# A change to a kernel

A Trainium2 kernel in raw Bass. Each change is traced through the code before it is run; then its result is given, and at the end why.

## The inputs

The reference program's inputs, by name, type and shape:

~~~text
L0_attn_x: float32 [4, 512, 128]
L0_attn_norm1_w: float32 [128]
L0_attn_norm2_w: float32 [128]
L0_attn_in_proj_w: float32 [640, 128]
L0_attn_out_proj_w: float32 [128, 128]
L0_attn_fc_w: float32 [512, 128]
L0_attn_proj_w: float32 [128, 512]
L0_ffn_w_up: float32 [512, 128]
L0_ffn_w_down: float32 [128, 512]
L1_attn_q_heads: float32 [128, 128]
L1_attn_k_heads: float32 [128, 128]
L1_attn_v_heads: float32 [128, 128]
L1_attn_output_proj: float32 [128, 128]
L1_ffn_router_w: float32 [128, 8]
L1_ffn_w1: float32 [8, 128, 512]
L1_ffn_b1: float32 [8, 512]
L1_ffn_w2: float32 [8, 512, 128]
L1_ffn_b2: float32 [8, 128]
L1_ffn_sw1: float32 [128, 512]
L1_ffn_sb1: float32 [512]
L1_ffn_sw2: float32 [512, 128]
L1_ffn_sb2: float32 [128]
L2_attn_W_qkv: float32 [128, 384]
L2_attn_b_qkv: float32 [384]
L2_attn_W_proj: float32 [128, 128]
L2_attn_b_proj: float32 [128]
L2_ffn_Win: float32 [128, 64]
L2_ffn_bin_: float32 [64]
L2_ffn_W1: float32 [64, 16]
L2_ffn_b1: float32 [64, 16]
L2_ffn_W2: float32 [64, 16]
L2_ffn_b2: float32 [64]
L2_ffn_Wout: float32 [64, 128]
L2_ffn_bout: float32 [128]
L3_attn_w_qkv: float32 [128, 384]
L3_attn_w_out: float32 [128, 128]
L3_attn_b_out: float32 [128]
L3_attn_void_q: float32 [1, 16, 1, 8]
L3_attn_void_k: float32 [1, 16, 1, 8]
L3_attn_void_v: float32 [1, 16, 1, 8]
L3_attn_attention_trace: float32 [16, 1, 1]
L3_attn_temperature_factor: float32 [16, 1, 1]
L3_ffn_ln_gamma: float32 [128]
L3_ffn_ln_beta: float32 [128]
L3_ffn_router_w: float32 [8, 128]
L3_ffn_gate_up_w: float32 [8, 512, 128]
L3_ffn_down_w: float32 [8, 128, 256]
~~~

## The kernel

This version passes the check below. Parts that the changes do not touch are left out, as marked.

~~~python
from contextlib import ExitStack
import numpy as np
import concourse.bass as bass
from concourse import mybir
F32 = mybir.dt.float32
BF16 = mybir.dt.bfloat16
U32 = mybir.dt.uint32
I32 = mybir.dt.int32
ALU = mybir.AluOpType
ACT = mybir.ActivationFunctionType
AX = mybir.AxisListType
P = 128
D = 128
B, S = 4, 512
NT = B * S // P
CT = S // P
H, HD = 16, 8
G, R = 4, 4
E = 8
SCAN = 64
CAP = 640
ROW = D + 1
NOWHERE = 4 * B * S
ET = CAP // P
HALF = CAP // 2
SLOTS = E * CAP
ROW3 = D + 2
PARTS3 = 2
TOKENS3 = B * S // PARTS3
TILES = 2 * NT // PARTS3 + E - 1
# ... lines 31 to 41 stand in the diff
GATE_SLOTS = {82: 2, 84: 4, 85: 4, 86: 4, 87: 4, 88: 5, 90: 3, 91: 4, 92: 4, 93: 4, 94: 4, 115: 2, 117: 4, 118: 4, 119: 4, 120: 4, 121: 5, 123: 1, 124: 5}
POS_SLOTS, SHARE_SLOTS, EXP_SLOTS = {90: 0, 123: 1}, {92: 0, 124: 1}, {83: 0, 116: 1}
GROUP1 = [range(0, 8), range(8, 12), range(12, 16)]
INSIDE1_SLOTS = {"tr": 39, "out": 41, "st": 42, "ln": 45, "r.tr": 47, "lg": 49}
GATE1_SLOTS = {82: 4, 84: 4, 85: 4, 86: 4, 87: 5, 89: 4, 90: 4, 91: 4, 115: 2, 117: 4, 118: 4, 119: 4, 120: 5, 122: 4, 123: 4, 124: 4}
EXP1_SLOTS, POS1_SLOTS, GATE1_FROM = {83: 0, 116: 1}, {89: 0, 122: 1}, {0: 0, 115: 1}
FIRST1_SLOTS = {**{93 + j: [j] for j in range(8)}, **{125 + j: [8 + j] for j in range(4)}}
SECOND1_SLOTS = {**{105 + j: [j] for j in range(8)}, 132: [8, 9], 133: [10, 11]}
# ... lines 50 to 60 stand in the diff
BEHIND_TILES = {20: range(0, 3), 21: range(3, 6), 22: range(6, 8)}
RES = float(1.0 / np.sqrt(2.0))
EPS32 = float(np.finfo(np.float32).eps)
NEG = -1.0e30
NCOMBO = 72
NLIN = 9
# ... lines 67 to 69 left out
WHOLE = B
# ... lines 71 to 77 left out
NORM_V = "{0}.bn {0}.mv {0}.ln"
# ... lines 79 to 82 left out
VECTOR_STEPS = words(" ".join([
# ... lines 84 to 88 left out
    "o3.tot o3.bn o3.mv r3.lg o3.ln",
    "e.first e.tot", NORM_V.format("e")]))
SCALAR_STEPS = words(" ".join([
    "m.sq m.xT m.k m.a m.g m.v m.qq m.lnq m.rq m.sq2 m.xT2", numbered("m.h", 4), "t.xT", numbered("t.h", 4), "t.hh",
    "p1.xT p1.q p1.k o1.xT r1.xT", numbered("sh.h", 4), EXPERTS_A, "p2.xT p2.q p2.k",
    "o2.xT ch.xT", numbered("ch.h", NJ), "p3.xT p3.q p3.k o3.xT r3.ln r3.xT r3.row"]))
# ... lines 95 to 102 left out
CHOICES = ("{0}max {0}sub {0}sum {0}rcp {0}prob {0}amax {0}aeq {0}arank {0}abest {0}apick {0}not {0}rest {0}bmax {0}beq {0}brank {0}bbest {0}bpick "
           "{0}one {0}two {0}k1 {0}at1 {0}p2 {0}s2 {0}own1 {0}slot1 {0}to1 {0}k2 {0}at2 {0}own2 {0}slot2 {0}to2")
GATES = " ".join(["{0}max {0}sub {0}sum {0}eps {0}rcp {0}prob {0}clip", PICK.format("{0}a"), "{0}m1 {0}rest", PICK.format("{0}b"),
                  "{0}both {0}m2 {0}s0 {0}s1 {0}at{1} {0}o0 {0}o1 {0}d0 {0}d1 {0}to"])
TILE_STEPS = "{0}n {0}le {0}to {0}ge {0}e {0}expert {0}w {0}own {0}skip {0}at {0}row"
# ... lines 108 to 113 left out
SCALAR_WHOLE = words("q0.exp q1.exp x2 q2.exp vk.t vk.w g0.exp g1.exp g2.exp")
# ... lines 115 to 117 left out
LAYER0_SCALAR = words("sq xT k a g v q hm sq2 xT2 h0 h1 h2 h3 t.xT t.h0 t.h1 t.h2 t.h3 p.xT p.q p.k")
LAYER0_VECTOR = words("ss xn decay memory y x1 ss2 xn2 tot ln t.xn ssp t.tot t.ln split values")
# ... lines 120 to 126 left out
COMBINE_VECTOR, COMBINE_VECTOR_TURNS = words("tot ln split values"), "010313021201RR3RRRRRRRR32RRR2R"
COMBINE_GPSIMD, COMBINE_GPSIMD_TURNS = words("rs"), "R0RR132RRRRRRR"
LAYER2_TENSOR, LAYER2_TENSOR_TURNS = words("o.tr o.out c.tr c.s c.out p.tr p.qk p.v p.vs"), "13103202110302312020101310021RR2R3RRRR2R3RRR3R32RR"
LAYER2_SCALAR, LAYER2_SCALAR_TURNS = words("o.xT c.xT h0 h1 h2 h3 h4 h5 h6 h7 p.xT p.q p.k"), "1302111111101301020030000232222222333330310011222333"
LAYER2_VECTOR, LAYER2_VECTOR_TURNS = words("o.tot o.ln c.tot c.ln split values scores"), "1310203211002021310103RRRRRR2R2RRR3R323RRR"
# ... lines 132 to 135 left out
    def __init__(self, sem, engine, chunk_steps, whole_steps, last_only=()):
# ... lines 137 to 140 left out
    def did(self, c, name):
        assert self.order[c][self.count[c]] == name, (c, name, self.order[c][self.count[c]])
        self.count[c] += 1
        return self.sems[c], 1
# ... lines 145 to 147 left out
    at, ramp = [0] * B, -LEAD
# ... lines 149 to 157 left out
def build_program(nc, args, out):
    ctx = ExitStack()
    with ctx:
# ... lines 161 to 164 left out
        V = Steps(sem, "vector", VECTOR_STEPS, VECTOR_WHOLE, words("x1.y0 x1.y1 x1.y2"))
# ... lines 166 to 168 left out
        vec, act, pool, pe, sp = nc.vector, nc.scalar, nc.gpsimd, nc.tensor, nc.sync
# ... lines 170 to 172 left out
        VPAD = sb("VPAD", [P, UNITS * CT * R * 32])
        W0 = sb("W0", [P, 3584])
        PS = ctx.enter_context(nc.psum_tensor("PS", [P, 8, 512], F32))
        def view(base, at, shape, dt=F32, parts=P):
# ... lines 177 to 184 left out
        def bank(i):
            return PS[:, i, :]
# ... lines 187 to 219 left out
        OQ = [view(arena, slot_at[s], [R, S], BF16) for s in range(NB)]
        OK = [view(arena, slot_at[s] + 1024, [R, S], BF16) for s in range(NB)]
# ... lines 222 to 224 left out
        MQ = [view(arena, max_at[s], [S], BF16) for s in range(NB)]
        MK = [view(arena, max_at[s] + 256, [S], BF16) for s in range(NB)]
        PB = view(arena, lanes[2].big, [2, R, S])
        VP = view(VPAD, 0, [UNITS, CT, R * 32]).rearrange("p u j (r d) -> p u j r d", r=R)
        W1E = view(VPAD, 0, [E, 512])
        W2E = view(VPAD, 4096, [E, 4, D])
        WE3 = view(VPAD, 0, [E * 768])
        x3 = [view(arena, lanes[3].big + 1024 + ROW3 * i, [ROW3]) for i in range(NTILE)]
        xT3 = [view(arena, lanes[0].tiles + ROW3 * NTILE + P * i, [P]) for i in range(4)]
        gate3, h3 = ([view(arena, lanes[1].tiles + n + 256 * i, [256]) for i in range(4)] for n in (0, 1024))
        hT3 = [view(arena, lanes[2].tiles + 256 * i, [256]) for i in range(4)]
        y3 = [view(arena, lanes[3].big + 2304 + D * i, [D]) for i in range(NBACK)]
# ... lines 237 to 248 left out
        cst["ident"], cst["headmean"] = sb("c_ident", [P, P])[:], sb("c_headmean", [P, P])[:]
        bf = {n: sb("b_" + n, [P, P], BF16) for n in ("ident",) + masks}
        ident = cst["ident"]
# ... lines 252 to 276 left out
        rw3, lng = sb("rw3", [P, E]), sb("lng", [P, 2])
# ... lines 278 to 281 left out
        counts, expert, begin = sb("counts", [P, E, 16]), sb("expert", [P, TILES]), sb("begin", [P, TILES])
        ahead, own3 = sb("ahead", [P, TILES, E]), sb("own3", [P, TILES, E])
        expert_at, row_at = sb("expert_at", [P, PARTS3 * TILES], I32), sb("row_at", [P, PARTS3 * TILES], I32)
# ... lines 285 to 301 left out
        tile_in, returned3 = [sem(f"tile_in{i}") for i in range(NTILE)], [sem(f"returned3_{i}") for i in range(NBACK)]
        turned3, multiplied3, back_turned3, summed3 = (sem(n) for n in ("turned3", "multiplied3", "back_turned3", "summed3"))
        copied3, gated3, stored3, silu3, hidden3, named3 = (
            sem(n) for n in ("copied3", "gated3", "stored3", "silu3", "hidden3", "named3"))
# ... lines 306 to 395 left out
        def sync_program():
# ... lines 397 to 556 left out
            def rows_behind(part, experts):
                sp.wait_ge(*V.at(WHOLE, f"t{part}.tail"))
                for e in experts:
                    at = nc.values_load(tail_at[0:1, part * E + e:part * E + e + 1], engines=[mybir.EngineType.SP], min_val=0, max_val=SLOTS3 - P,
                                        skip_runtime_bounds_check_because="a count is at most the tokens of the part")
                    load(zeroed3[part], slots3[bass.ds(at, P)], zeros[:])
            rows_behind(0, range(E))
            for t in range(ALL3):
# ... lines 565 to 576 left out
                at = nc.values_load(row_at[0:1, t:t + 1], engines=[mybir.EngineType.SP], min_val=0, max_val=SLOTS3 - P,
                                    skip_runtime_bounds_check_because="the row is clamped to the last tile of the table")
# ... lines 579 to 587 left out
        def tensor_program():
# ... lines 589 to 592 left out
            def product(c, b, w, x, name):
                pe.matmul(bank(b), w, x, start=True, stop=True).then_inc(*T.did(c, name))
            def token_major(c, b, lhs, rhs, nf, name):
                for j in range(CT):
                    for f in range(nf):
                        mm = pe.matmul(PS[:, b, j * D:(j + 1) * D], lhs(f, j), rhs(f), start=(f == 0), stop=(f == nf - 1))
                mm.then_inc(*T.did(c, name))
# ... lines 600 to 622 left out
            def layer0(slot):
                pe.wait_ge(ident_in, 16)
                for step, c in taken(LAYER0_TENSOR, LAYER0_TENSOR_TURNS):
# ... lines 626 to 673 left out
                    elif step == "pr":
                        pe.wait_ge(*A.at(c, "m.h3"))
# ... lines 676 to 689 left out
                    elif step == "dn":
                        pe.wait_ge(*A.at(c, "t.h3"))
                        token_major(c, L.A, lambda f, j: L.hT[:, f, j * P:(j + 1) * P], lambda f: w_dn[:, f, :], 4, "t.dn")
                    elif step == "sum":
                        pe.wait_ge(*PO.at(c, "t.s1"))
                        for j in range(CT):
                            mm = pe.matmul(PS[:, L.B, j:j + 1], L.hsq[:, 0, j * P:(j + 1) * P], ones[:, 0:1], start=True, stop=True)
                        mm.then_inc(*T.did(c, "t.sum"))
# ... lines 698 to 705 left out
            def attention(a):
# ... lines 707 to 721 left out
                def maxima(job):
# ... lines 723 to 729 left out
                    for i in range(2):
                        rows = slice(32 * (2 * rp + i), 32 * (2 * rp + i) + 32)
                        mm = pe.matmul(PS[:, b + i, 0:nk], MQ[s][rows, qt * P:(qt + 1) * P], MK[s][rows, 0:nk], start=True, stop=True)
                    if o["qk"]:
                        for i in range(2):
                            mm = pe.matmul(PS[:, b + i, qt * P:(qt + 1) * P], bf["ident"][:], bf[o["qk"]][:],
                                           start=False, stop=True, skip_group_check=True)
                    mm.then_inc(ring_filled, 1)
# ... lines 738 to 742 left out
                def scores(job):
# ... lines 744 to 754 left out
                    for i in range(2):
                        r, b = 2 * rp + i, score_bank(score_use[a, job] + i)
                        mm = pe.matmul(PS[:, b, q0:S], OK[s][:, r, kt * P:(kt + 1) * P], OQ[s][:, r, q0:S],
                                       start=True, stop=True)
                        if o["kq"]:
                            mm = pe.matmul(PS[:, b, kt * P:(kt + 1) * P], bf["ident"][:], bf[o["kq"]][:],
                                           start=False, stop=True, skip_group_check=True)
                        mm.then_inc(scored, 1)
                def values(block):
# ... lines 764 to 770 left out
                    for r in range(R):
                        mm = pe.matmul(PS[32 * r:32 * r + 32, 7, q0:S], VP[:, u, kt, r, :], PB[:, kt % 2, r, q0:S],
                                       start=(kt == 0), stop=True, skip_group_check=True)
                    mm.then_inc(valued, 1)
                def output(u):
                    b = ring_banks("output", u)
                    pe.wait_ge(evacuated, a * UNITS + u + 1)
                    for j in range(CT):
                        mm = pe.transpose(PS[:, b, j * P:(j + 1) * P], oT[:, j * P:(j + 1) * P], ident)
                    mm.then_inc(ring_filled, 1)
# ... lines 781 to 797 left out
            def inside1(t):
# ... lines 799 to 805 left out
                elif step == "r.tr":
                    pe.wait_ge(*V.at(c, "o1.ln"))
# ... lines 808 to 818 left out
            def places1(g):
                tiles, n = GROUP1[g], len(GROUP1[g])
                first, second, count = places_of(g)
                for pos, M in ((first, M1b), (second, M2b)):
                    mm = pe.matmul(pos, bf["tri"][:], M[:, tiles.start:tiles.stop], start=True, stop=True)
                    for j in range(tiles.stop - 1):
                        i = max(j - tiles.start + 1, 0)
                        mm = pe.matmul(pos[:, i:n], onesb[:], M[:, j:j + 1].broadcast_to([P, n - i, E]), start=False, stop=True, skip_group_check=True)
                for j in range(tiles.stop):
                    mm = pe.matmul(count, onesb[:], M1b[:, j], start=(j == 0), stop=(j == tiles.stop - 1))
                return mm
            def inside3(t):
# ... lines 831 to 837 left out
                elif step == "r.tr":
                    pe.wait_ge(*A.at(c, "r3.ln"))
# ... lines 840 to 852 left out
            def turn3(b, src):
                for j in range(CT):
                    mm = pe.transpose(PS[:, b, j * P:(j + 1) * P], src[:, j, :], ident)
                return mm
            def out3(c, b, w):
                for j in range(CT):
                    mm = pe.matmul(PS[:, b, j * D:(j + 1) * D], lanes[c].xT[:, j * P:(j + 1) * P], w, start=True, stop=True)
                return mm
            def logits3(c, b, w):
                for j in range(CT):
                    mm = pe.matmul(PS[:, b, j * E:(j + 1) * E], lanes[c].xT[:, j * P:(j + 1) * P], w[:], start=True, stop=True)
                return mm
            def after_attention1():
                pe.wait_ge(shared_in, 32)
                pe.wait_ge(*ring_freed[ring_use[0, "output", UNITS - 1]])
                for name in words(AFTER1_TENSOR):
# ... lines 869 to 874 left out
                    elif step == "r.tr":
                        pe.wait_ge(*V.at(c, "o1.ln"))
# ... lines 877 to 894 left out
                    else:
                        pe.wait_ge(*A.at(c, "sh.h3"))
# ... lines 897 to 928 left out
            def expert1_tile(e, j):
# ... lines 930 to 934 left out
                for f in range(4):
                    mm = pe.matmul(expert1_out(e, j), lanes[k].eh[:, f, j * P:(j + 1) * P], W2E[:, e, f, :], start=(f == 0), stop=(f == 3))
                if j == 4:
                    mm.then_inc(*T.did(k, f"x{r}.o4"))
                elif j == 3:
                    mm.then_inc(*T.did(k, f"x{r}.o"))
                elif e == E - 1:
                    mm.then_inc(*T.did(k, f"x{r}.o{j}"))
            def void_weights():
                pe.wait_ge(l3w_in, 16 * 2)
                pe.transpose(PS[:, 6, 0:D], w3qkv[:, 0:D], ident).then_inc(*T.did(WHOLE, "vk.t"))
# ... lines 946 to 948 left out
            def void_scores(c):
                L = lanes[c]
                pe.wait_ge(*A.at(c, "p3.k"))
                for j in range(CT):
                    mm = pe.matmul(PS[:, L.A, j * H:(j + 1) * H], L.xT[:, j * P:(j + 1) * P], vkw[:], start=True, stop=True)
                mm.then_inc(*T.did(c, "p3.vs"))
            def combine_and_prep(slot):
# ... lines 956 to 960 left out
                for step, c in taken(COMBINE_TENSOR, COMBINE_TENSOR_TURNS):
# ... lines 962 to 964 left out
                    if step == "tr":
                        turned_input(c, "p2", "cb.ln")
# ... lines 967 to 973 left out
            def layer2(slot):
                for step, c in taken(LAYER2_TENSOR, LAYER2_TENSOR_TURNS):
# ... lines 976 to 985 left out
                    elif step == "c.tr":
                        pe.wait_ge(*V.at(c, "o2.ln"))
# ... lines 988 to 994 left out
                    elif step == "p.tr":
                        turned_input(c, "p3", "ch.ln")
# ... lines 997 to 1002 left out
            def places3(g):
                tiles, first = GROUP3[g], GROUP_PART[g] * NT // 2
                n = len(tiles)
                pos = PS[:, counts_bank(g), 0:n * E + E].rearrange("p (j e) -> p j e", e=E)
                mm = pe.matmul(pos[:, 0:n], bf["tri"][:], M1b[:, tiles.start:tiles.stop], start=True, stop=True)
                for j in range(first, tiles.stop - 1):
                    i = max(j - tiles.start + 1, 0)
                    mm = pe.matmul(pos[:, i:n], onesb[:], M1b[:, j:j + 1].broadcast_to([P, n - i, E]),
                                   start=False, stop=True, skip_group_check=True)
                for j in range(first, tiles.stop if g != 1 else first):
                    mm = pe.matmul(pos[:, n], onesb[:], M1b[:, j], start=(j == first), stop=(j == tiles.stop - 1))
                return mm
            def last_chunk3(step):
# ... lines 1016 to 1021 left out
                elif step == "r.tr":
                    pe.wait_ge(*A.at(c, "r3.ln"))
                    turn3(b, lanes[c].rows[:, 0, :, 0:D]).then_inc(*T.did(c, "r3.tr"))
                elif step == "lg":
                    pe.wait_ge(*A.at(c, "r3.xT"))
                    logits3(c, b, rw3).then_inc(*T.did(c, "r3.lg"))
                elif step == "pos2":
# ... lines 1029 to 1069 stand in the diff
                        mm.then_inc(back_turned3, 1)
                    if beat in TAIL_TENSOR:
                        last_chunk3(TAIL_TENSOR[beat])
            attend = [attention(a) for a in range(3)]
            layer0(attend[0])
            for t in rest(LAYER0_TENSOR_TURNS):
                attend[0](t)
            after_attention1()
            experts1()
# ... lines 1079 to 1086 left out
        def scalar_program():
            def evacuate(c, tag, b, dst, name=None):
                act.wait_ge(*T.at(c, tag))
                act.copy(dst, bank(b)).then_inc(*A.did(c, name))
            def activated(c, tag, b, dst, func, name, **kw):
                act.wait_ge(*T.at(c, tag))
                act.activation(dst, bank(b), func, **kw).then_inc(*A.did(c, name))
            def blank_rows(a, c):
                act.wait_ge(*PO.at(WHOLE, "zeros"))
                act.wait_ge(*(T.at(c, "t.sum"), V.at(c, "cb.tot"), T.at(c, "ch.out"))[a])
                act.copy(view(arena, lanes[c].big, [2 * R * S]), zeros[:, 0:1].broadcast_to([P, 2 * R * S])).then_inc(blanked[c], 1)
            def operand(c, tag, n, scale, bias):
# ... lines 1099 to 1101 left out
                act.activation(L.parts[:, n, 0, :], bank(b), ACT.Identity, scale=scale, bias=bias)
                act.activation(L.pair[:, n, :], bank(b), ACT.Identity, scale=scale, bias=bias).then_inc(*A.did(c, f"{tag}.{part}"))
            def layer0():
                act.dma_start(w_in, args["L0_attn_in_proj_w"]).then_inc(win_in, 16)
                act.dma_start(n1[:], args["L0_attn_norm1_w"]).then_inc(win_in, 16)
                act.dma_start(ident, args["c_ident"]).then_inc(ident_in, 16)
                act.wait_ge(*PO.at(WHOLE, "eps"))
                for step, c in taken(LAYER0_SCALAR, LAYER0_SCALAR_TURNS):
                    L = lanes[c]
                    M = L.tmp
# ... lines 1112 to 1135 left out
                    elif step in ("h0", "h1", "h2", "h3"):
# ... lines 1137 to 1140 left out
                    elif step in ("t.h0", "t.h1", "t.h2", "t.h3"):
                        n = int(step[3])
                        activated(c, f"t.u{n}", (L.A, L.B)[n % 2], L.hT[:, n, :], ACT.Gelu, f"t.h{n}")
                        if n == 3:
                            act.wait_ge(*A.at(c, "t.h3"))
# ... lines 1146 to 1154 left out
            def attention(a):
# ... lines 1156 to 1172 left out
                def evacuation(u):
# ... lines 1174 to 1176 left out
                    act.copy(oT, bank(7)).then_inc(evacuated, 1)
# ... lines 1178 to 1188 left out
            def inside1(t):
                step, c = inside(0, t)
                if step in ("tr", "r.tr"):
                    use = ring_use[0, step, c]
                    act.wait_ge(ring_filled, use + 1)
                    act.copy(lanes[c].xT, bank(2 * (use % 2))).then_inc(*A.did(c, "o1.xT" if step == "tr" else "r1.xT"))
                if t in EXP1_SLOTS:
                    exponential1(EXP1_SLOTS[t])
            def exponential1(g):
                act.wait_ge(*V.at(WHOLE, f"q{g}.sub"))
                group = LG[:, GROUP1[g].start:GROUP1[g].stop]
                act.activation(group, group, ACT.Exp).then_inc(*A.did(WHOLE, f"q{g}.exp"))
            def inside3(t):
                step, c = inside(2, t)
                if step in ("tr", "r.tr"):
                    use = ring_use[2, step, c]
                    act.wait_ge(ring_filled, use + 1)
                    if step == "tr":
                        act.copy(lanes[c].xT, bank(2 * (use % 2))).then_inc(*A.did(c, "o3.xT"))
                    else:
                        act.activation(lanes[c].xT, bank(2 * (use % 2)), ACT.Identity, scale=lng[:, 0:1], bias=lng[:, 1:2]).then_inc(*A.did(c, "r3.xT"))
                elif step == "r.ln":
                    row3(c)
                elif step == "row":
                    act.copy(lanes[c].rows[:, 1, :, 0:D], lanes[c].rows[:, 0, :, 0:D]).then_inc(*A.did(c, "r3.row"))
                if t in EXP_SLOTS:
                    exponential3(EXP_SLOTS[t])
            def row3(c):
# ... lines 1217 to 1221 left out
                t.then_inc(*A.did(c, "r3.ln"))
            def after_attention1():
                act.wait_ge(moe_in, 16 * 4)
                for name in words(AFTER1_SCALAR):
# ... lines 1226 to 1233 left out
                    elif step == "row":
                        act.wait_ge(*V.at(c, "o1.ln"))
                        for j in range(CT):
                            t = act.copy(X2[j][:, 0:D], L.X[:, j, :])
# ... lines 1238 to 1259 left out
            def expert1_turned(e):
# ... lines 1261 to 1263 left out
                act.copy(L.exT[:, 0:512], bank(L.A)).then_inc(*A.did(k, f"x{r}.xT"))
                act.copy(L.exT[:, 512:CAP], PS[:, L.B, 0:CAP - 512]).then_inc(*A.did(k, f"x{r}.xT4"))
# ... lines 1266 to 1272 left out
            def void_weights():
                act.wait_ge(*T.at(WHOLE, "vk.t"))
                act.copy(turned_wq[:], PS[:, 6, 0:D]).then_inc(*A.did(WHOLE, "vk.t"))
                act.wait_ge(*T.at(WHOLE, "vk.w"))
                act.copy(vkw[:], PS[:, 6, D:D + H]).then_inc(*A.did(WHOLE, "vk.w"))
# ... lines 1278 to 1310 left out
            def exponential3(g):
                act.wait_ge(*V.at(WHOLE, f"g{g}.sub"))
                group = LG[:, GROUP3[g].start:GROUP3[g].stop]
                act.activation(group, group, ACT.Exp).then_inc(*A.did(WHOLE, f"g{g}.exp"))
            def last_chunk3(step):
# ... lines 1316 to 1318 left out
                elif step == "r.xT":
                    activated(c, "r3.tr", L.A, L.xT, ACT.Identity, "r3.xT", scale=lng[:, 0:1], bias=lng[:, 1:2])
                elif step == "row":
                    act.copy(L.rows[:, 1, :, 0:D], L.rows[:, 0, :, 0:D]).then_inc(*A.did(c, "r3.row"))
                elif step == "r.ln":
                    row3(c)
# ... lines 1325 to 1341 stand in the diff
                        act.copy(hT3[t % 4], PS[:, 2 * (t % 3), P:3 * P]).then_inc(gated3, 1)
            layer0()
            attention(0)
            after_attention1()
            experts1()
            combine_and_prep()
            attention(1)
            layer2()
            attention(2)
            experts3()
        def vector_program():
# ... lines 1353 to 1356 left out
            def statistics(c, src, tag):
# ... lines 1358 to 1365 left out
            def normalised(c, src, dst, tag):
# ... lines 1367 to 1370 left out
                t.then_inc(*V.did(c, tag + ".ln"))
# ... lines 1372 to 1379 left out
            def head_values(c, tag, bias=None):
                L = lanes[c]
                vec.wait_ge(*T.at(c, tag + ".v"))
                for j in range(CT):
                    o = VP[:, c * G:(c + 1) * G, j, :, 0:HD]
                    i = chunk_of(L.B)[:, j, :].rearrange("p (g r d) -> p g r d", g=G, r=R)
                    if bias is None:
# ... lines 1387 to 1404 left out
            def layer0(slot):
                vec.wait_ge(*PO.at(WHOLE, "heads"))
                for step, c in taken(LAYER0_VECTOR, LAYER0_VECTOR_TURNS):
# ... lines 1408 to 1411 left out
                    M = L.tmp
                    first = M["heads"].rearrange("p (c s) -> p c s", s=SCAN)[:, :, 0:1]
# ... lines 1414 to 1421 left out
                    elif step == "decay":
# ... lines 1423 to 1425 left out
                        vec.tensor_scalar(M["clamped"], M["a"], 0.6, 0.9995, ALU.max, ALU.min).then_inc(*V.did(c, "m.cl"))
                        vec.wait_ge(*V.at(c, "m.cl"))
                        vec.tensor_copy(M["cut"], M["clamped"]).then_inc(*V.did(c, "m.cut"))
                        vec.tensor_copy(first, M["clamped"].rearrange("p (c s) -> p c s", s=SCAN)[:, :, 0:1]).then_inc(*V.did(c, "m.heads"))
# ... lines 1430 to 1435 left out
                    elif step == "memory":
# ... lines 1437 to 1441 left out
                        vec.tensor_tensor_scan(M["cut"], M["clamped"], M["u"], 0.0, ALU.mult, ALU.add).then_inc(*V.did(c, "m.mem"))
                    elif step == "y":
                        vec.wait_ge(*A.at(c, "m.rq"))
                        vec.tensor_tensor(M["q"], bank(L.B), M["q"], ALU.mult).then_inc(*V.did(c, "m.qn"))
# ... lines 1446 to 1471 left out
                    elif step == "t.xn":
                        vec.wait_ge(*PO.at(c, "t.rs"))
                        vec.wait_ge(*V.at(c, "m.ln"))
# ... lines 1475 to 1613 left out
            def choices1(g):
                tag, n, own = f"q{g}.", len(GROUP1[g]), slice(GROUP1[g].start, GROUP1[g].stop)
                lg, m1, m2, other, m = LG[:, own], M1[:, own], M2[:, own], G2[:, 0:n], mk[:, 0:n]
                over_all = m.unsqueeze(2).broadcast_to([P, n, E])
                if g == 0:
                    vec.wait_ge(const_in, 16 * 3)
                    vec.tensor_scalar(slot_row[:, 0], rank[:], -float(CAP), float(CAP * E - 2 * SLOTS), ALU.mult, ALU.add).then_inc(*V.did(WHOLE, "row1"))
# ... lines 1621 to 1631 left out
                vec.wait_ge(*A.at(WHOLE, tag + "exp"))
# ... lines 1633 to 1649 left out
                vec.tensor_copy(M1b[:, own], m1).then_inc(*V.did(WHOLE, tag + "one"))
                yield
                vec.tensor_copy(M2b[:, own], m2).then_inc(*V.did(WHOLE, tag + "two"))
# ... lines 1653 to 1657 left out
                first, second, count = places_of(g)
                p2, k2 = P2[:, own], K2[:, 0:n]
                vec.scalar_tensor_tensor(m1, first, float(CAP), m1, ALU.is_lt, ALU.mult).then_inc(*V.did(WHOLE, tag + "k1"))
                yield
                vec.tensor_tensor(other, first, slot_row[:, 0].unsqueeze(1).broadcast_to([P, n, E]), ALU.add).then_inc(*V.did(WHOLE, tag + "at1"))
# ... lines 1663 to 1675 left out
                vec.tensor_scalar(scatter_to[:, 0, own], slot[:, 0:n], 2.0 * SLOTS, None, ALU.add).then_inc(*V.did(WHOLE, tag + "to1"))
                yield
                vec.scalar_tensor_tensor(k2, k2, float(CAP), m2, ALU.is_lt, ALU.mult).then_inc(*V.did(WHOLE, tag + "k2"))
# ... lines 1679 to 1688 left out
                vec.tensor_scalar(scatter_to[:, 1, own], kept[:, 0:n], 2.0 * SLOTS, None, ALU.add).then_inc(*V.did(WHOLE, tag + "to2"))
# ... lines 1690 to 1705 left out
            def shares1():
                vec.wait_ge(*V.at(WHOLE, "total"))
                vec.scalar_tensor_tensor(M2[:], P2[:], float(CAP), M2[:], ALU.is_lt, ALU.mult).then_inc(*V.did(WHOLE, "mask2"))
# ... lines 1709 to 1846 left out
            def gates3(g):
# ... lines 1848 to 1858 left out
                vec.wait_ge(*A.at(WHOLE, tag + "exp"))
# ... lines 1860 to 1882 left out
                vec.tensor_tensor(M1b[:, j0:j0 + n], m1, m2, ALU.add).then_inc(*V.did(WHOLE, tag + "both"))
# ... lines 1884 to 1899 left out
                vec.tensor_tensor(rest2, pos, base3[:, part].unsqueeze(1).broadcast_to([P, n, E]), ALU.add).then_inc(*V.did(WHOLE, tag + "at"))
# ... lines 1901 to 1918 left out
                vec.tensor_copy(to3[:, :, j0:j0 + n], place3[:, :, j0:j0 + n]).then_inc(*V.did(WHOLE, tag + "to"))
                yield
            def tiles3(part):
                tag, own = f"t{part}.", slice(part * TILES, (part + 1) * TILES)
                every = [P, TILES, E]
# ... lines 1924 to 1930 left out
                vec.tensor_reduce(passed[:], ahead[:, 0:E], AX.X, ALU.add).then_inc(*V.did(WHOLE, tag + "to"))
                yield
                vec.wait_ge(*V.at(WHOLE, tag + "to"))
                vec.tensor_tensor(ahead[:], tile3[:, 0].unsqueeze(2).broadcast_to(every), passed[:].unsqueeze(1).broadcast_to(every), ALU.is_ge
                                  ).then_inc(*V.did(WHOLE, tag + "ge"))
                yield
                vec.wait_ge(*V.at(WHOLE, tag + "ge"))
# ... lines 1938 to 1944 stand in the diff
                vec.wait_ge(*V.at(WHOLE, tag + "w"))
                vec.tensor_tensor(own3[:], ahead[:], weigh[:].unsqueeze(1).broadcast_to(every), ALU.mult).then_inc(*V.did(WHOLE, tag + "own"))
                yield
                vec.wait_ge(*V.at(WHOLE, tag + "own"))
                vec.tensor_reduce(begin[:], own3[:], AX.X, ALU.add).then_inc(*V.did(WHOLE, tag + "skip"))
                yield
                vec.wait_ge(*V.at(WHOLE, tag + "skip"))
                vec.tensor_tensor(begin[:], begin[:], tile3[:, 1 + part], ALU.add).then_inc(*V.did(WHOLE, tag + "at"))
                yield
                vec.wait_ge(*V.at(WHOLE, tag + "at"))
                vec.tensor_scalar(row_at[:, own], begin[:], float(SLOTS3 - P), None, ALU.min).then_inc(*V.did(WHOLE, tag + "row"))
# ... lines 1956 to 1961 left out
            def last_chunk3(step):
                c, L = 3, lanes[3]
                if step == "tot":
# ... lines 1965 to 1967 left out
                    statistics(c, L.tot, "o3")
# ... lines 1969 to 1971 left out
            def end_step(c, step):
                L = lanes[c]
                if step == "first":
                    vec.wait_ge(found3[c], 32)
                    vec.scalar_tensor_tensor(L.tot, L.X, 2.0, L.found[:, 0], ALU.mult, ALU.add).then_inc(*V.did(c, "e.first"))
                elif step == "tot":
                    vec.wait_ge(*V.at(c, "e.first"))
                    vec.tensor_tensor(L.tot, L.tot, L.found[:, 1], ALU.add).then_inc(*V.did(c, "e.tot"))
                elif step == "statistics":
                    vec.wait_ge(*V.at(c, "e.tot"))
                    statistics(c, L.tot, "e")
# ... lines 1983 to 2004 stand in the diff
                        vec.tensor_copy(y3[t % NBACK], PS[:, 7, t % 4 * D:t % 4 * D + D]).then_inc(stored3, 1)
                    if beat in TAIL_VECTOR:
                        last_chunk3(TAIL_VECTOR[beat])
                    g, steps = TAIL_GATES.get(beat, (0, 0))
                    for n in range(steps):
                        next(gates[g])
                    if beat in TAIL_NORMS:
                        c = TAIL_NORMS[beat]
                        normalised(c, lanes[c].tot, lanes[c].X, "o3")
                    if beat in END_BEATS:
                        end_step(*END_BEATS[beat])
                assert [next(g, None) for g in gates] == [None] * len(GROUP3)
                left = range(2, B)
                for c in left:
                    for step in ("first", "tot", "statistics"):
                        end_step(c, step)
                    if c > left.start:
                        end_step(c - 1, "normalised")
                end_step(B - 1, "normalised")
# ... lines 2024 to 2041 left out
        def gpsimd_program():
# ... lines 2043 to 2148 left out
            def second_ids1(g):
                own = slice(GROUP1[g].start, GROUP1[g].stop)
                pool.wait_ge(scattered[g], 16 * len(GROUP1[g]))
                pool.tensor_copy(X[:, own, D], token_rows[:, 1, own]).then_inc(*PO.did(WHOLE, f"ids1_{g}"))
            def second1(j, row):
# ... lines 2154 to 2157 left out
                pool.indirect_dma_start(slots_x, bass.IndirectOffsetOnAxis(ap=scatter_to[:, 1, j:j + 1], axis=0),
                                        row, None, bounds_check=SLOTS - 1, oob_is_err=False).then_inc(scattered[g], 16)
# ... lines 2160 to 2169 left out
            def after_attention1():
                norm(3, "o1")
                pool.wait_ge(*V.at(3, "o1.ln"))
# ... lines 2173 to 2180 left out
            def experts1():
                for r in range(2):
                    for k in range(B):
                        pool.wait_ge(expert_x[k], 16 * (r + 1))
                        pool.tensor_scalar(lanes[k].back[:, r], lanes[k].ex[:, :, D], 1.0, float(NOWHERE), ALU.mult, ALU.add
                                           ).then_inc(*PO.did(k, f"x{r}.id"))
                    for k in range(B):
                        pool.wait_ge(*PO.at(k, f"x{r}.id"))
                        for j in range(ET):
                            pool.wait_ge(*V.at(k, f"x{r}.y4" if (r, k) < (1, B - 1) else ("x1.y0", "x1.y1", "x1.y2", "x1.y", "x1.y4")[j]))
                            pool.indirect_dma_start(rows_y, bass.IndirectOffsetOnAxis(ap=lanes[k].back[:, r, j:j + 1], axis=0),
# ... lines 2192 to 2198 left out
            def layer2(slot):
# ... lines 2200 to 2202 left out
                for step, c in taken(LAYER2_GPSIMD, LAYER2_GPSIMD_TURNS):
# ... lines 2204 to 2208 left out
                    elif step == "c.xb":
                        pool.wait_ge(*V.at(c, "o2.ln"))
# ... lines 2211 to 2230 left out
            def scatter3(i):
                j, n = i // 2, i % 2
                c, g = j // CT, [j in tiles for tiles in GROUP3].index(True)
                if i % (2 * CT) == 0:
                    pool.wait_ge(*PO.at(c, "r3.sh"))
                    pool.wait_ge(*A.at(c, "r3.row"))
                    pool.wait_ge(*V.at(WHOLE, f"g{g}.to"))
                pool.indirect_dma_start(slots3, bass.IndirectOffsetOnAxis(ap=to3[:, n, j:j + 1], axis=0), lanes[c].rows[:, n, j % CT, :], None,
                                        bounds_check=SLOTS3 - 1, oob_is_err=False).then_inc(scattered3[g], 16)
            def inside3(t):
                step, c = inside(2, t)
                if t in BIAS_SLOTS:
                    pool.wait_ge(*V.at(BIAS_SLOTS[t], "p3.low"))
                    biased(BIAS_SLOTS[t], "o3", b3o)
                if step == "st":
                    roots3(c)
                if t in SHARE_SLOTS:
                    shares3(SHARE_SLOTS[t])
# ... lines 2249 to 2260 stand in the diff
                    norm(END_TILES[t], "e")
                pool.wait_ge(named3, t + 1)
                pool.wait_ge(stored3, t + 1)
# ... lines 2264 to 2285 stand in the diff
            def attention(a):
                o = ATT[a]
                def max_rows(u):
                    k = a * UNITS + u
                    if o["void"]:
                        pool.wait_ge(void_low, u + 1)
# ... lines 2292 to 2321 left out
                def slot(t):
                    job = max_job(t)
                    if job is not None and job % 8 == 7:
                        max_rows(job // 8)
                    if turned_unit(t) is not None:
                        row_of_maxima(turned_unit(t))
                    if o["void"] and exp_job(t) is not None and t % 8 == 4:
# ... lines 2329 to 2353 left out
def layout(x):
# ... lines 2355 to 2422 left out
    for s in range(3):
        own, behind = pos // P == s, pos // P > s
# ... lines 2425 to 2430 left out
    for s in range(4):
        own, behind = pos // P == s, pos // P > s
# ... lines 2433 to 2450 left out
~~~

## The check

Each version is built for the chip and then run in the instruction-level simulator with its race detector on. The run must end, and the outputs must be finite and agree with the reference within bounds. A version can fail by a data race, a semaphore race, a deadlock, NaN or inf, wrong values, a read of memory that it has not written, or a refusal by the build. The simulator fills memory that was never written with NaN and refuses most reads of bytes that still belong to an earlier tile.

## Change 1, to the kernel above

~~~diff
--- before.py
+++ after.py
@@ -31,11 +31,11 @@
 PLACES3 = TOKENS3 + P
 SLOTS3 = PARTS3 * E * PLACES3 + P
 ALL3 = PARTS3 * TILES
-END_BEATS = {39: (0, "first"), 40: (0, "tot"), 41: (0, "statistics"), 43: (0, "normalised"),
-             44: (1, "first"), 45: (1, "tot"), 46: (1, "statistics"), 48: (1, "normalised")}
+END_BEATS = {40: (0, "first"), 41: (0, "tot"), 42: (0, "statistics"), 44: (0, "normalised"),
+             45: (1, "first"), 46: (1, "tot"), 47: (1, "statistics"), 49: (1, "normalised")}
 END_TILES = {39: 0, 44: 1}
 NTILE, NBACK = 8, 16
-AHEAD3 = 4
+WIDE3 = 6 * D
 INSIDE = 3
 INSIDE_SLOTS = {"tr": 39, "out": 41, "st": 42, "r.ln": 45, "r.tr": 47, "lg": 49, "row": 50}
 BIAS_SLOTS = {20: 0, 52: 1, 84: 2, 116: 3}
@@ -50,11 +50,11 @@
 IDS1_SLOTS = {104: 0, 131: 1}
 AFTER1_TENSOR = "3.tr 0.f01 3.out 1.f01 0.f2 0.f3 2.f01 3.r.tr 1.f2 1.f3 0.sum 3.lg 2.f2 2.f3 1.sum 3.pos 2.sum 3.f01 3.f2 3.f3 3.sum"
 AFTER1_SCALAR = "3.xT 0.h0 0.h1 1.h0 1.h1 0.h2 0.h3 2.h0 2.h1 3.r.xT 3.row 1.h2 1.h3 2.h2 3.exp 2.h3 3.h0 3.h1 3.h2 3.h3"
-TAIL_TENSOR = {0: "tr", 1: "out", 4: "r.tr", 5: "lg", 9: "pos2"}
-TAIL_SCALAR = {0: "xT", 3: "r.ln", 4: "r.xT", 6: "exp", 8: "row"}
-TAIL_VECTOR = {1: "tot", 5: "lg"}
-TAIL_NORMS = {14: 3, 15: 0, 17: 1, 19: 2}
-TAIL_GATES = {5: (2, 2), 6: (2, 6), 7: (2, 6), 8: (2, 6), 9: (2, 3), 10: (2, 8), 11: (2, 5), 12: (2, 6)}
+TAIL_TENSOR = {0: "tr", 1: "out", 5: "r.tr", 6: "lg", 10: "pos2"}
+TAIL_SCALAR = {0: "xT", 5: "r.ln", 6: "r.xT", 8: "exp", 10: "row"}
+TAIL_VECTOR = {1: "tot", 6: "lg"}
+TAIL_NORMS = {15: 3, 16: 0, 18: 1, 20: 2}
+TAIL_GATES = {6: (2, 2), 7: (2, 6), 8: (2, 6), 9: (2, 6), 10: (2, 3), 11: (2, 8), 12: (2, 5), 13: (2, 6)}
 TAIL_SCATTERS = {8: 2}
 GROUP3 = [range(0, 8), range(8, 12), range(12, 16)]
 GROUP_PART = [0, 1, 1]
@@ -1029,41 +1029,41 @@
                     pe.wait_ge(*V.at(WHOLE, "g2.both"))
                     places3(2).then_inc(*T.did(WHOLE, "g2.pos"))
             def experts3():
-                def expert_of(t):
+                def weights_of(t):
                     if t % TILES == 0:
                         pe.wait_ge(*V.at(WHOLE, f"t{t // TILES}.row"))
-                    return nc.values_load(expert_at[0:1, t:t + 1], engines=[mybir.EngineType.PE], min_val=0, max_val=E - 1,
-                                          skip_runtime_bounds_check_because="the expert is clamped to the last one")
+                    at = nc.values_load(expert_at[0:1, t:t + 1], engines=[mybir.EngineType.PE], min_val=0, max_val=(E - 1) * WIDE3,
+                                        skip_runtime_bounds_check_because="the expert is clamped to the last one")
+                    return WE3[:, bass.ds(at, WIDE3)]
                 pe.wait_ge(ffn3_in, 16 * 2 * E)
                 pe.wait_ge(*ring_freed[-1])
-                experts = {0: expert_of(0)}
-                for beat in range(ALL3 + 3):
-                    if 1 <= beat <= ALL3:
-                        t = beat - 1
+                weights = {}
+                for beat in range(ALL3 + 4):
+                    if 2 <= beat < ALL3 + 2:
+                        t = beat - 2
                         if t >= 3:
                             pe.wait_ge(hidden3, t - 2)
                         pe.wait_ge(copied3, t + 1)
-                        pe.matmul(bank(2 * (t % 3) + 1), xT3[t % 4], WE3[:, bass.ds(experts[t] * 768, 512)], start=True, stop=True
-                                  ).then_inc(multiplied3, 1)
+                        pe.matmul(bank(2 * (t % 3) + 1), xT3[t % 4], weights[t][:, 0:4 * P], start=True, stop=True).then_inc(multiplied3, 1)
                     if beat < ALL3:
                         t = beat
-                        if t >= 3:
-                            pe.wait_ge(gated3, t - 2)
                         pe.wait_ge(tile_in[t % NTILE], 16 * (t // NTILE + 1))
                         pe.transpose(PS[:, 2 * (t % 3), 0:P], x3[t % NTILE][:, 0:D], ident).then_inc(turned3, 1)
-                        if t + 1 < ALL3:
-                            experts[t + 1] = expert_of(t + 1)
-                    if beat >= 3:
-                        t = beat - 3
-                        if t >= 1:
-                            pe.wait_ge(stored3, t)
+                    if 1 <= beat <= ALL3:
+                        weights[beat - 1] = weights_of(beat - 1)
+                    if beat >= 4:
+                        t = beat - 4
+                        if t >= 4:
+                            pe.wait_ge(stored3, t - 3)
                         pe.wait_ge(gated3, t + 1)
                         for f in range(2):
                             mm = pe.matmul(PS[:, 7, t % 4 * D:t % 4 * D + D], hT3[t % 4][:, f * P:(f + 1) * P],
-                                           WE3[:, bass.ds(experts[t] * 768 + 512 + f * D, D)], start=(f == 0), stop=(f == 1))
+                                           weights[t][:, 4 * P + f * D:4 * P + (f + 1) * D], start=(f == 0), stop=(f == 1))
                         mm.then_inc(summed3, 1)
-                    if 2 <= beat < ALL3 + 2:
-                        t = beat - 2
+                    if 3 <= beat < ALL3 + 3:
+                        t = beat - 3
+                        if t >= 3:
+                            pe.wait_ge(gated3, t - 2)
                         pe.wait_ge(hidden3, t + 1)
                         for f in range(2):
                             mm = pe.transpose(PS[:, 2 * (t % 3), P + f * P:2 * P + f * P], h3[t % 4][:, f * P:(f + 1) * P], ident)
@@ -1325,17 +1325,17 @@
                 else:
                     exponential3(2)
             def experts3():
-                for beat in range(ALL3 + 1):
+                for beat in range(ALL3 + 3):
                     if beat in TAIL_SCALAR:
                         last_chunk3(TAIL_SCALAR[beat])
-                    if beat < ALL3:
-                        t = beat
+                    if 2 <= beat < ALL3 + 2:
+                        t = beat - 2
                         if t >= 4:
                             act.wait_ge(hidden3, t - 3)
                         act.wait_ge(multiplied3, t + 1)
                         act.activation(gate3[t % 4], PS[:, 2 * (t % 3) + 1, 0:256], ACT.Silu, scale=x3[t % NTILE][:, D:D + 1]).then_inc(silu3, 1)
-                    if beat >= 1:
-                        t = beat - 1
+                    if beat >= 3:
+                        t = beat - 3
                         if t >= 4:
                             act.wait_ge(summed3, t - 3)
                         act.wait_ge(back_turned3, t + 1)
@@ -1938,7 +1938,7 @@
                 vec.tensor_reduce(expert[:], ahead[:], AX.X, ALU.add).then_inc(*V.did(WHOLE, tag + "e"))
                 yield
                 vec.wait_ge(*V.at(WHOLE, tag + "e"))
-                vec.tensor_scalar(expert_at[:, own], expert[:], float(E - 1), None, ALU.min).then_inc(*V.did(WHOLE, tag + "expert"))
+                vec.tensor_scalar(expert_at[:, own], expert[:], float(E - 1), float(WIDE3), ALU.min, ALU.mult).then_inc(*V.did(WHOLE, tag + "expert"))
                 yield
                 vec.scalar_tensor_tensor(weigh[:], need[:], -float(P), base3[:, PARTS3 + part], ALU.mult, ALU.add).then_inc(*V.did(WHOLE, tag + "w"))
                 yield
@@ -1983,22 +1983,26 @@
                 else:
                     normalised(c, L.tot, L.X, "e")
             def experts3():
-                for beat in range(ALL3 + 3):
+                for beat in range(ALL3 + 4):
                     if beat < ALL3:
                         t = beat
+                        i = t % NBACK
                         if t >= 4:
                             vec.wait_ge(multiplied3, t - 3)
                         vec.wait_ge(turned3, t + 1)
                         vec.tensor_scalar(xT3[t % 4], PS[:, 2 * (t % 3), 0:P], lng[:, 0:1], lng[:, 1:2], ALU.mult, ALU.add).then_inc(copied3, 1)
-                    if 1 <= beat <= ALL3:
-                        t = beat - 1
+                        if t >= NBACK:
+                            vec.wait_ge(returned3[i], 16 * (t // NBACK))
+                        vec.wait_ge(tile_in[t % NTILE], 16 * (t // NTILE + 1))
+                        vec.tensor_scalar(name3[:, i:i + 1], x3[t % NTILE][:, D + 1:D + 2], 1.0, float(NOWHERE), ALU.mult, ALU.add).then_inc(named3, 1)
+                    if 2 <= beat < ALL3 + 2:
+                        t = beat - 2
                         if t >= 4:
                             vec.wait_ge(back_turned3, t - 3)
                         vec.wait_ge(silu3, t + 1)
-                        vec.scalar_tensor_tensor(h3[t % 4], PS[:, 2 * (t % 3) + 1, 256:512], x3[t % NTILE][:, D:D + 1], gate3[t % 4], ALU.mult, ALU.mult
-                                                 ).then_inc(hidden3, 1)
-                    if beat >= 3:
-                        t = beat - 3
+                        vec.scalar_tensor_tensor(h3[t % 4], PS[:, 2 * (t % 3) + 1, 256:512], x3[t % NTILE][:, D:D + 1], gate3[t % 4], ALU.mult, ALU.mult).then_inc(hidden3, 1)
+                    if beat >= 4:
+                        t = beat - 4
                         if t >= NBACK:
                             vec.wait_ge(returned3[t % NBACK], 16 * (t // NBACK))
                         vec.wait_ge(summed3, t + 1)
@@ -2249,12 +2253,6 @@
                 for at, g in SHARE_SLOTS.items():
                     if 0 <= t - at - 1 < 2 * len(GROUP3[g]):
                         scatter3(2 * GROUP3[g].start + t - at - 1)
-            def name_of(t):
-                i = t % NBACK
-                if t >= NBACK:
-                    pool.wait_ge(returned3[i], 16 * (t // NBACK))
-                pool.wait_ge(tile_in[t % NTILE], 16 * (t // NTILE + 1))
-                pool.tensor_scalar(name3[:, i:i + 1], x3[t % NTILE][:, D + 1:D + 2], 1.0, float(NOWHERE), ALU.mult, ALU.add).then_inc(named3, 1)
             def row_back(t):
                 i = t % NBACK
                 if t in END_TILES:
@@ -2264,22 +2262,13 @@
                 pool.indirect_dma_start(rows_y, bass.IndirectOffsetOnAxis(ap=name3[:, i:i + 1], axis=0), y3[i], None,
                                         bounds_check=2 * B * S - 1, oob_is_err=False).then_inc(returned3[i], 16)
             def experts3():
-                for t in range(AHEAD3):
-                    name_of(t)
                 roots3(3)
-                named = AHEAD3
                 for t in range(ALL3):
                     if t in TAIL_SCATTERS:
                         g = TAIL_SCATTERS[t]
                         shares3(g)
                         for i in range(2 * GROUP3[g].start, 2 * GROUP3[g].stop):
                             scatter3(i)
-                            if i % 2 and named < TILES:
-                                name_of(named)
-                                named += 1
-                    if named < (TILES if t < max(TAIL_SCATTERS) else ALL3) and named - t < NBACK - 1:
-                        name_of(named)
-                        named += 1
                     row_back(t)
                 for c in range(2, B):
                     norm(c, "e")
~~~

### Trace

1. The diff in order:
 - END_BEATS and the TAIL tables shift by one beat or two. AHEAD3 goes and WIDE3 = 768 comes.
 - Tensor `experts3`: `weights_of` loads a pre-multiplied offset and slices WE3. The multiply lags two beats instead of one, the back-turn three instead of two, the output product four instead of three. The `gated3` wait moves from the x transpose to the back-turn. The `stored3` wait goes from t to t-3. Touches PSUM banks 0 to 5 and 7.
 - Scalar `experts3`: silu at beat-2, gating copy at beat-3, ALL3+3 beats.
 - Vector `tiles3`: `expert_at` is min, then multiply by WIDE3.
 - Vector `experts3`: takes over `name3`/`named3`; hidden at beat-2, store at beat-4.
 - Pool: `name_of` and its calls are removed.

2. Constants. TILES = 2*16/2+8-1 = 23, ALL3 = 46. Does the tensor slice stay inside WE3? The largest offset is 7*768 = 5376, plus 768 = 6144 = E*768. Slices 0:512, 512:640 and 640:768 cover the old 512 and 512+f*D. The values are integers below 2^24, exact in fp32 and stored as I32. The min/mult pair is a Vector op on SBUF of the kind used elsewhere. The values match.

3. Are weights ready and kept? `weights_of(beat-1)` runs for beats 1..46 and the multiply of t runs at beat t+2, so tile 0 is loaded at beat 1 and used at beats 2 and 4; tile 45 is loaded at 46 and used at 47 and 49. The t%23==0 load waits for `t{part}.row`, which follows the `expert` write on the same dependency chain (`expert` precedes `own`, `skip`, `at`, `row`, each with a wait on its predecessor; the `expert` count is an earlier increment of the same Vector counter). Closed.

4. Names. Vector beat t waits `tile_in[t%8]` for 16*(t//8+1), then writes `name3[:, t%16]`; from t=16 it waits `returned3[i]` at 16*(t//16), which is tile t-16 returned. Pool waits `named3` t+1 and `stored3` t+1 before the scatter. Can this cycle? Pool stops at t=8 for `g2.to`, which the Vector generator produces by beat 13. Vector needs no `returned3` before beat 16. No cycle. When x3 is reloaded depends on Sync lines left out.

5. Tail order. PE beat 5 `r.tr` needs Scalar `r.ln`, which stands first in Scalar beat 5; reaching it needs gates up to tile 1, fed by PE beat 4. PE beat 6 `lg` needs `r.xT`, first in Scalar beat 6. Vector beat 6 then computes `sub`, Scalar beat 8 runs `exp`, and Vector beat 7 can wait for it. Scalar beat 7 needs multiplied 6 and back_turned 5, both from PE beat 7, which needs copied 6 and hidden 5 from Vector beats 5 and 6. No cycle. `pos2` at PE beat 10 needs `both`, in Vector beats up to 9 or 10. The Vector generator lines that decide the exact step are left out, but all gates moved by one beat along with it.

6. Banks 0, 2, 4. Tile t and tile t-3 share bank 2*(t%3). PE beat t: transpose x[t] into columns 0:128 and raise `turned3` to t+1; output product t-4; then back-turn t-3 into columns 128:384 of the same bank. Take t=6: x[6] goes to bank 0, then h[3] goes to bank 0. Vector beat 6 reads bank 0 columns 0:128 after `turned3` >= 7. What holds the PE back-turn behind that read? Its own waits are `gated3` >= 1 (from t-2 with t=3) and `hidden3` >= 4. Hidden of tile 3 is done in Vector beat 5, before the copy of tile 6. The output product of tile 2 waits `gated3` >= 3, which does not depend on copied 6. `copied3` >= 7 is waited for only at PE beat 8.
 So a PE write and a Vector read of bank 0, all quadrants, are unordered. The bytes differ, but the Trainium skill's PSUM page states that a TensorE write and a Vector access to one bank and quadrant at once collide whatever the columns, and that guarding goes by bank.

7. Was this ordered before the change? Old PE waited for `gated3` >= t-2 before transposing x[t], so back-turn t-3 and its Scalar read were finished; the back-turn of t followed multiply t, which followed copied t. That exclusion is lost. In the new version the Scalar copy of h[3] from bank 0 (after `back_turned3` >= 4) can also overlap the Vector copy of x[6] from bank 0: nothing from copied 6 reaches it. A second pair.

8. Bank 7. Output product t writes quarter t%4, and Vector reads quarter t%4 for `y3`. Old: `stored3` >= t, so tile t-1 had been read out. New: `stored3` >= t-3 for t >= 4, and no wait for t = 1, 2, 3. For t=1 at PE beat 5: does anything cover the store of tile 0 in Vector beat 4? PE has waited for copied 4 (beat 5's multiply of tile 3), made in Vector beat 3, and `gated3` >= 2, which needs hidden 1 from Vector beat 3. The store of tile 0 comes later in Vector beat 4. Hence unordered: PE writes bank 7 columns 128:256 while Vector may read columns 0:128. At t=20, `stored3` >= 17 leaves the read of tile 19 open likewise. The last, t=45, leaves 44 open.

9. Byte-level overlap. Quarter t%4 is rewritten only after tile t-4 is stored; x transpose t rewrites columns 0:128 after copied t-3 through the multiply of t-3 in an earlier beat; back-turn t-3 waits for `gated3` t-5, which is tile t-6. Those are closed. Only bank-level exclusion is missing.

10. Banks 1, 3, 5. Multiply t waits `hidden3` >= t-2, tile t-3 done, after its silu. h3, hT3 and gate3 depths of four hold through `back_turned3`, `summed3` and `hidden3` waits at t-3. Closed.

11. Weighing. Values, slices, semaphore counts and progress hold. The new accesses of steps 6 to 8 share a bank and quadrants between engines with no wait between them, from the first tiles on. A detector that tracks banks reports the first such pair; the check counts bank conflicts as races. The remaining doubt is whether it flags disjoint columns. The forecast is a data race over a PSUM bank.

Verdict before the run: it fails with a data race (chance of passing: 13 in 100).

### Result

The version failed with a data race.

~~~text
PsumBankConflict: PSUM bank conflict (core 0): DVE READ(PS) and the earlier PE WRITE(PS) both use PSUM bank 0, partitions 0-31, and nothing orders them: the earlier instruction is PE instruction #4496 and engine DVE is only synchronized with PE instructions through #4494.
Prior Instruction I-7806 :  PE Matmult out=[dt.float32@PS_set+256:[[4096, 128], [1, 128]]] in=[dt.float32@c_ident_set:[[128, 128], [1, 128]], dt.float32@arena_set+12672:[[32768, 128], [1, 128]]] start_tensor_calc=True stop_tensor_calc=True is_transpose=True tile_size=(128, 128) tile_position=(0, 0)  update:S[back_turned3]++1
Current Instruction I-14696 : DVE TensorScalarPtr wait:S[turned3]>=4 out=[dt.float32@arena_set+4752:[[32768, 128], [1, 128]]] in=[dt.float32@PS_set:[[4096, 128], [1, 128]], dt.float32@lng_set:[[2, 128], [1, 1]], dt.float32@lng_set+1:[[2, 128], [1, 1]]] op0=AluOpType.mult reverse0=False op1=AluOpType.add reverse1=False apply_transpose=False is_tensor_scalar_addr=False is_scalar_tensor_tensor=False is_tensor_tensor_scan=False negate_second_output=False  update:S[copied3]++1
~~~

## Trying a fix

Step 6 found it: PE #4496 is tile 0's back-turn into bank 0, beside the DVE copy of tile 3 (`turned3` >= 4). Back-turns must wait for `copied3`, which also orders step 7's pair; step 8's bank 7 slip needs the old `stored3` wait.

~~~diff
--- before.py
+++ after.py
@@ -1054,6 +1054,6 @@
                     if beat >= 4:
                         t = beat - 4
-                        if t >= 4:
-                            pe.wait_ge(stored3, t - 3)
+                        if t >= 1:
+                            pe.wait_ge(stored3, t)
                         pe.wait_ge(gated3, t + 1)
                         for f in range(2):
@@ -1066,4 +1066,5 @@
                             pe.wait_ge(gated3, t - 2)
                         pe.wait_ge(hidden3, t + 1)
+                        pe.wait_ge(copied3, min(t + 4, ALL3))
                         for f in range(2):
                             mm = pe.transpose(PS[:, 2 * (t % 3), P + f * P:2 * P + f * P], h3[t % 4][:, f * P:(f + 1) * P], ident)
~~~

The back-turn of tile t now follows the Vector copy of t+3, and the Scalar read follows through `back_turned3`. Product t follows the store of t-1. Of PE's work, both awaited Vector steps need only what comes earlier, so the beats should not cycle; `min` caps the count at 46. The new risk is a cycle through the Vector tail steps, whose waits are partly left out, or a fault in the Sync reloads of `x3` that this one hid. Chance of passing: 77 in 100.

The patched version passed the check.

The pass confirms the two waits together; neither hunk was run alone, and the patched version was not run on a chip. It orders the accesses that share a bank, giving up the back-turn's overlap with the x copy of t+3 and the change's looser `stored3` wait. "Back-turns must wait for `copied3`" is too strong: a back-turn bank apart from `PS[:, 2 * (t % 3), 0:P]` would serve too, if one were free and the accesses in it were ordered. The forecast left Vector tail and Sync waits open as partly unprinted.

## Why change 1 failed

The Trainium skill's PSUM page decides it: order goes by bank and quadrant, not by columns, and PE writes overlapping Vector reads were measured as `PSUM_COLLISION` with wrong reads, so a chip is exposed whenever the two overlap. Before the change, `gated3` >= t-2 stood before the x transpose, and each back-turn came after its own multiply, which waits for `copied3` >= t+1. The change issues the x transpose of t+3 before the back-turn of t, and no wait of that back-turn covers the copy of t+3.

The trace in hindsight. Step 6 decided it, working t=6 against tile 3; the reported pair came a turn earlier, where the `gated3` wait does not apply. The result settles step 11's doubt: disjoint columns of one bank are flagged. Step 8's bank 7 pair was not reported, since the run stopped first; the patched version closes it with `pe.wait_ge(stored3, t)`, but no run showed that pair by itself. Steps 4 and 5 rested partly on Sync and gate lines left out; the patched version keeps those parts and ran to the end.

To carry over. When a pipeline stage is delayed by more beats, recheck for each PSUM bank and quadrant whether the accesses of different tiles by two engines, reads included, are still ordered; disjoint columns do not separate them.
